# A change to a kernel

A Trainium2 kernel in raw Bass. Each change is traced through the code before it is run; then its result is given, and at the end why.

## The inputs

From the reference program:

~~~python
kernel_name = 'mk_conv_seq_d4_conv_nchw512_r2_d8dd5d'
~~~

The reference program's inputs, by name, type and shape:

~~~text
x: float32 [16, 256, 32, 32]
L0_conv_Wq: float32 [128, 256]
L0_conv_bq: float32 [128]
L0_conv_Wk: float32 [128, 256]
L0_conv_bk: float32 [128]
L0_conv_Wv: float32 [128, 256]
L0_conv_bv: float32 [128]
L0_conv_Wr: float32 [256, 128]
L0_conv_br: float32 [256]
L0_conv_gamma: float32 [256]
L0_conv_beta: float32 [256]
L0_conv_running_mean: float32 [256]
L0_conv_running_var: float32 [256]
L1_conv_gn_scale: float32 [256]
L1_conv_gn_bias: float32 [256]
L1_conv_w_qkv: float32 [768, 256]
L1_conv_b_qkv: float32 [768]
L1_conv_w_proj: float32 [256, 256]
L1_conv_b_proj: float32 [256]
L2_conv_norm1_w: float32 [256]
L2_conv_norm1_b: float32 [256]
L2_conv_kv_w: float32 [512, 256]
L2_conv_kv_b: float32 [512]
L2_conv_norm2_w: float32 [256]
L2_conv_norm2_b: float32 [256]
L2_conv_out_w: float32 [256, 256]
L2_conv_out_b: float32 [256]
L3_conv_bias: float32 [256]
L3_conv_up_filter: float32 [12]
L3_conv_down_filter: float32 [12]
~~~

## The kernel

This version passes the check below. Parts that the changes do not touch are left out, as marked.

~~~python
from contextlib import ExitStack
import concourse.bass as bass
from concourse import mybir
ALU = mybir.AluOpType
ACT = mybir.ActivationFunctionType
AX_X = mybir.AxisListType.X
F32 = mybir.dt.float32
F32R = mybir.dt.float32r
B, C, H, W = 16, 256, 32, 32
P = 128
CT = C // P
N = H * W
HALF = N // 2
NT = N // P
CR = C // 2
Q4 = 4
HEADS, DH = 8, 32
GROUPS4 = HEADS // Q4
UNITS = GROUPS4 * 2
STACK = 3 * DH
EPS = 1e-5
UPH = 2 * H
UPT = UPH // 2
TAPS = 12
REACH = 3
WIN = 2 * REACH + 1
ROOT2 = float(2.0 ** 0.5)
SLOPE = 0.2
VEC = {}
# ... lines 30 to 33 left out
NVEC = sum(n for _, n in VEC.values())
LEAD = 2
STEPS = UNITS * NT
SIDE = {
# ... lines 38 to 48 left out
OF_B, OF_J = ("q1", "k1", "v1"), ("l0", "corr", "soft", "av", "wr", "stats1", "norm1", "q0", "k0", "v0")
FIRST = [name for names in SIDE.values() for name in names if name.startswith(OF_J)]
def beside(n, i, j):
    for name in SIDE.get(n, ()):
        if name == "copy_x" or name.startswith(OF_B) or (i is not None and not name.startswith(OF_J)) \
                or (j is not None and name.startswith(OF_J)):
            yield name
START = 1
class Signal:
    def __init__(self, sem, per_image, size=1):
        self.sem, self.per_image, self.size = sem, per_image, size
    def __call__(self, image, k):
        image, away = image if isinstance(image, tuple) else (image, 0)
        return image * (self.per_image * self.size) + ((away * self.per_image + k) * self.size + START)
def number(image):
    return image[0] + image[1] if isinstance(image, tuple) else image
def chain_kernel(nc, x, weights, vectors, rows, filters, consts, out):
    with ExitStack() as ctx:
        def sb(name, shape, dt=F32, over=None):
            return (over or ctx).enter_context(nc.sbuf_tensor(name, shape, dt))
        looped = []
        def signal(name, per_image, size=1):
            made = Signal(ctx.enter_context(nc.semaphore(name)), per_image, size)
            if per_image:
                looped.append(made)
            return made
        ps = ctx.enter_context(nc.psum_tensor("ps", [P, 8, HALF], F32))
# ... lines 76 to 105 left out
        pick = sb("pick", [8 * Q4, 4, P])
        spare = sb("spare", [P, 1])
        xn1 = sb("xn1", [P, CT, N])
        ks = sb("ks", [P, HEADS, N], F32R)
        qs = sb("qs", [P, UNITS, Q4, HALF], F32R)
        vo = sb("vo", [P, NT, HEADS, DH])
        stat = sb("stat", [P, 2, 4 * Q4])
        rsum = sb("rsum", [P, 4 * Q4])
        mrow = sb("mrow", [4 * Q4, P], F32R)
        srow = sb("srow", [8 * Q4, 2, P])
        prob = sb("prob", [P, 2, Q4, HALF])
        recs = sb("recs", [P, HALF])
        att1 = sb("att1", [P, GROUPS4, N])
# ... lines 119 to 152 left out
        def v(name, i=0):
            at = VEC[name][0]
            return vec[:, at + i:at + i + 1]
        def vv(name):
            at, n = VEC[name]
            return vec[:, at:at + n]
        def both(at=6):
            return ps[:, at:at + 2, :].rearrange("p a n -> p (a n)")
        def gn_ps(n):
            return ps[:, 7 if n == 2 else 6, 0:2 * CT].rearrange("p (c s) -> p c s", s=2)
        consts_in = signal("consts_in", 0)
        prep_v = signal("prep_v", 0)
        prep_p = signal("prep_p", 0)
# ... lines 166 to 189 left out
        stack_ok = [signal(f"stack_ok{g}", 6 * Q4, 16) for g in range(GROUPS4)]
        v1_mm = signal("v1_mm", 2)
        v1_ok = signal("v1_ok", 4)
        max_mm = signal("max_mm", STEPS * 2)
        max_ok = signal("max_ok", STEPS * 2)
        sum_ok = signal("sum_ok", STEPS * 2)
        rec_ok = signal("rec_ok", UNITS)
        row_mm = signal("row_mm", UNITS)
        row_ok = signal("row_ok", UNITS * 2)
        row_in = signal("row_in", UNITS, 16)
# ... lines 200 to 202 left out
        spread_mm = signal("spread_mm", UNITS)
        spread_ok = signal("spread_ok", UNITS)
# ... lines 205 to 241 left out
                 (pick, consts["pick"]),
                 (up_h, filters["up_h"]), (up_w, filters["up_w"]), (dn_h, filters["dn_h"]), (dn_w, filters["dn_w"])]
        PREP_V = 27
        PREP_P = 4
        def periods(eng, first, period, last):
            first()
            period(0, None, 1)
            with eng.Fori(1, B - 1) as b:
                period((b, 0), (b, -1), (b, 1))
            period(B - 1, B - 2, None)
            last(B - 1)
        def copied(eng, n, *images):
            if n % 4 or not isinstance(images[0], tuple):
                return images
            register = eng.alloc_register(f"image_at_step{n}")
            eng.reg_mov(register, images[0][0])
            copy = eng.snap(register, min_val=1, max_val=B - 2)
            return [(copy, away) for _, away in images]
        def row_step(n, j):
            if n % NT != NT - 1 - LEAD:
                return None
            u = n // NT + 1
            return u if u < UNITS else (0 if j is not None else None)
        block = ctx.enter_context(nc.Block())
        @block.sync
        def _(sp):
            for made in looped:
                sp.sem_inc(made.sem, START)
            for dst, src in loads:
                sp.dma_start(dst[:, 0:WIN] if dst is dn_h else dst[tuple(slice(None) for _ in dst.shape)], src).then_inc(consts_in.sem, 16)
            def load(j):
                for ct in range(CT):
                    sp.dma_start(xb[:, ct, :], x[number(j), ct * P:(ct + 1) * P, :]).then_inc(x_in.sem, 16)
            def copy_x(b, i, j):
                if i is not None:
                    sp.wait_ge(xn2_ok.sem, xn2_ok(i, 2))
                sp.dma_start(xa[:, :, :], xb[:, :, :]).then_inc(xa_in.sem, 16)
                if j is not None:
                    sp.wait_ge(xa_in.sem, xa_in(b, 1))
                    load(j)
            def stack(b, before, g, part):
                sp.wait_ge(hi1_ok.sem, hi1_ok(b, 2 * g + part + 1))
                sp.wait_ge(lo1_ok.sem, lo1_ok(b, 2 * g + part + 1))
                if before is not None:
                    sp.wait_ge(s_mm.sem, s_mm(before, STEPS * Q4 // 2 * (g + 1)))
                for h in range(Q4):
                    for r, of in enumerate(((hi1, lo1, hi1), (hi1, hi1, lo1))[part]):
# ... lines 289 to 296 left out
                              .then_inc(stack_ok[g].sem, 16)
            def rows_in(b, u):
                sp.wait_ge(row_ok.sem, row_ok(b, 2 * u + 1))
                sp.dma_start(qs[STACK:STACK + 1, u, :, :].bitcast(F32), mrow[:, :].bitcast(F32))\
                    .then_inc(row_in.sem, 16)
            def store(i, ct):
                sp.wait_ge(o3_ok.sem, o3_ok(i, ct + 1))
                sp.dma_start(out[number(i), ct * P:(ct + 1) * P, :], o3[:, ct, :]).then_inc(stored.sem, 16)
            def side(name, b, i, j):
                if name == "copy_x":
                    copy_x(b, i, j)
                elif name in ("q1", "k1"):
                    stack(b, i, 1, int(name == "k1"))
                elif name in ("q0", "k0"):
                    stack(j, b, 0, int(name == "k0"))
                elif name in ("dn03", "dn13"):
                    store(i, int(name[2]))
            def first():
                load(0)
                for name in FIRST:
                    side(name, None, None, 0)
                rows_in(0, 0)
            def period(b, i, j):
                for n in range(STEPS):
                    b, i, j = copied(sp, n, b, i, j)
                    if n and row_step(n - 1, j) is not None:
                        u = row_step(n - 1, j)
                        rows_in(b if u else j, u)
                    for name in [*beside(2 * n, i, j), *beside(2 * n + 1, i, j)]:
                        side(name, b, i, j)
            def last(i):
                for names in SIDE.values():
                    for name in names:
                        if not name.startswith(OF_B + OF_J) and name != "copy_x":
                            side(name, None, i, None)
            periods(sp, first, period, last)
            sp.wait_ge(stored.sem, stored(B, 0))
        @block.gpsimd
        def _(pool):
            pool.memset(minus_half[:, :], -0.5).then_inc(prep_p.sem, 1)
            pool.wait_ge(prep_p.sem, 1)
            pool.memset(ks[STACK:STACK + 1, :, :].bitcast(F32), 1.0).then_inc(prep_p.sem, 1)
            pool.wait_ge(prep_p.sem, 2)
            pool.wait_ge(consts_in.sem, 16 * len(loads))
            pool.tensor_scalar(inv0[:, :], vv("var"), EPS, None, ALU.add).then_inc(prep_p.sem, 1)
            pool.wait_ge(prep_p.sem, 3)
            pool.tensor_tensor(inv0[:, :], inv0[:, :], minus_half[:, :], ALU.pow).then_inc(prep_p.sem, 1)
            def side(name, b, i, j):
                if name in ("norm1a", "norm2a", "norm3a"):
                    n = int(name[4]) - 1
                    pool.wait_ge(gn_v[n].sem, gn_v[n](j if n == 0 else i, 9))
                    pool.tensor_tensor(rstd[:, n, :], gve[:, n, :], minus_half[:, :], ALU.pow).then_inc(gn_p[n].sem, 1)
            def first():
                for name in FIRST:
                    side(name, None, None, 0)
            def period(b, i, j):
                for n in range(STEPS):
                    b, i, j = copied(pool, n, b, i, j)
                    for name in [*beside(2 * n, i, j), *beside(2 * n + 1, i, j)]:
                        side(name, b, i, j)
            def last(i):
                for names in SIDE.values():
                    for name in names:
                        if not name.startswith(OF_B + OF_J):
                            side(name, None, i, None)
            periods(pool, first, period, last)
        @block.vector
        def _(dve):
            dve.wait_ge(consts_in.sem, 16 * len(loads))
            dve.wait_ge(prep_p.sem, PREP_P)
            done = 0
            def prepared(ins):
                nonlocal done
                done += 1
                ins.then_inc(prep_v.sem, 1)
# ... lines 372 to 389 left out
            def stepper(n, i, k):
                def step(ins):
                    nonlocal k
                    k += 1
                    ins.then_inc(gn_v[n].sem, 1)
                def last():
                    dve.wait_ge(gn_v[n].sem, gn_v[n](i, k))
                return step, last
# ... lines 398 to 431 left out
            def apply_norm(n, dst, src, ok):
                for ct in range(CT):
                    dve.tensor_scalar(dst[:, ct, :], src[:, ct, :], ga[:, n, ct:ct + 1], gb[:, n, ct:ct + 1],
                                      ALU.mult, ALU.add).then_inc(ok.sem, 1)
            def turn(j, m):
                dst, pattern = ((qT0, "p (h w) -> p h w"), (kT0, "p (h w) -> p h w"), (vT0, "p (h w) -> p w h"))[m]
                dve.wait_ge(l0_sb.sem, l0_sb(j, m + 1))
                dve.transpose(dst[:, :, :], slots0[:, m % 2, :].rearrange(pattern, h=H)).then_inc(tr0.sem, 1)
# ... lines 440 to 447 left out
            def weights0(j):
                dve.wait_ge(exp0.sem, exp0(j, 1))
                dve.transpose(pT0, e0).then_inc(pT0_ok.sem, 1)
                dve.tensor_reduce(sum0[:, :], e0, AX_X, ALU.add).then_inc(sum0_ok.sem, 1)
                dve.wait_ge(sum0_ok.sem, sum0_ok(j, 1))
                dve.reciprocal(sum0[:, :], sum0[:, :]).then_inc(sum0_ok.sem, 1)
            def result0(j):
                dve.wait_ge(sum0_ok.sem, sum0_ok(j, 2))
                dve.wait_ge(av0.sem, av0(j, 1))
                dve.tensor_tensor(y0, ps[:, 6:8, :].rearrange("p a (c n) -> p (a c) n", n=32),
                                  sum0[:, :].unsqueeze(2).to_broadcast([P, 32, 32]), ALU.mult).then_inc(y0_ok.sem, 1)
                dve.wait_ge(y0_ok.sem, y0_ok(j, 1))
                dve.transpose(yc0[:, :, :].rearrange("p h w -> p w h"),
                              y0.rearrange("p c w -> p w c")).then_inc(yc0_ok.sem, 1)
            def residual0(j, ct):
                dve.wait_ge(wr_mm.sem, wr_mm(j, ct + 1))
                dve.scalar_tensor_tensor(out=xb[:, ct, :], in0=both(), scalar=inv0[:, ct:ct + 1], in1=xb[:, ct, :],
                                         op0=ALU.mult, op1=ALU.add).then_inc(res0.sem, 1)
                dve.wait_ge(res0.sem, res0(j, ct + 1))
                dve.tensor_scalar(xb[:, ct, :], xb[:, ct, :], add0[:, ct:ct + 1], None, ALU.add).then_inc(x1_ok.sem, 1)
            def low(b, g, part):
                k = 2 * g + part
                dve.wait_ge(hi1_ok.sem, hi1_ok(b, k + 1))
                dve.scalar_tensor_tensor(out=lo1[:, part, :], in0=both(), scalar=v("b_qk", k),
                                         in1=hi1[:, part, :].bitcast(F32), op0=ALU.add, op1=ALU.subtract)\
                    .then_inc(lo1_ok.sem, 1)
            def values_in(b, g):
                dve.wait_ge(v1_mm.sem, v1_mm(b, g + 1))
                for m in range(2):
                    dve.tensor_tensor(vo[:, 4 * m:4 * m + 4, g * Q4:(g + 1) * Q4, 0:DH],
                                      ps[:, 6 + m, :].rearrange("p (s h d) -> p s h d", s=4, d=DH),
                                      rowc[:, g * P:(g + 1) * P].rearrange("p (s h d) -> p s h d", s=1, d=DH)
                                      .to_broadcast([P, 4, Q4, DH]), ALU.add).then_inc(v1_ok.sem, 1)
            def max_steps(b, m, pair):
                k = 4 * (2 * (m % 2) + pair) + m % NT // 2
                dve.wait_ge(max_mm.sem, max_mm(b, 2 * m + pair + 1))
                dve.tensor_reduce(stat[:, 0, k:k + 1], both(2), AX_X, ALU.max, negate=True).then_inc(max_ok.sem, 1)
            def sums_in(b, u):
                dve.wait_ge(sum_ok.sem, sum_ok(b, 2 * NT * (u + 1)))
                dve.reciprocal(stat[:, 1, :], rsum[:, :]).then_inc(rec_ok.sem, 1)
            def rows_turned(b, u):
                dve.wait_ge(row_mm.sem, row_mm(b, u + 1))
                dve.wait_ge(row_in.sem, row_in(b, u))
                dve.tensor_copy(mrow[:, :], ps[0:4 * Q4, 2, 0:P]).then_inc(row_ok.sem, 1)
                dve.wait_ge(spread_mm.sem, spread_mm(b, u - 1))
                dve.tensor_copy(srow[:, u % 2, :], ps[0:8 * Q4, 2, 0:P]).then_inc(row_ok.sem, 1)
            def reciprocals_in(b, u):
                dve.wait_ge(spread_mm.sem, spread_mm(b, u + 1))
                dve.wait_ge(att_ok.sem, att_ok(b, u))
                dve.tensor_copy(recs[:, :], ps[:, 5, :]).then_inc(spread_ok.sem, 1)
            def normalise(b, u):
                g, th = u // 2, u % 2
                dve.wait_ge(av_mm.sem, av_mm(b, (u + 1) * NT))
                dve.wait_ge(spread_ok.sem, spread_ok(b, u + 1))
                dve.tensor_tensor(att1[:, g, th * HALF:(th + 1) * HALF], ps[:, 4, :], recs[:, :],
                                  ALU.mult).then_inc(att_ok.sem, 1)
            def residual1(i, ct):
                dve.wait_ge(proj_mm.sem, proj_mm(i, ct + 1))
                dve.wait_ge(xa_in.sem, xa_in(i, 1))
                dve.scalar_tensor_tensor(out=xa[:, ct, :], in0=both(), scalar=v("b_proj", ct), in1=xa[:, ct, :],
                                         op0=ALU.add, op1=ALU.add).then_inc(x2_ok.sem, 1)
            def kv_in(i, m):
                if m == 0:
                    dve.memset(v2[:, :, C:C + 1], 1.0).then_inc(ones2.sem, 1)
                for t in (2 * m, 2 * m + 1):
                    dve.wait_ge(kv_mm.sem, kv_mm(i, t + 1))
                    dve.tensor_tensor(k2[:, t, :], ps[:, 6 + t % 2, 0:C], rowc[:, C:2 * C], ALU.add).then_inc(kv_ok.sem, 1)
                    dve.tensor_tensor(v2[:, t, 0:C], ps[:, 6 + t % 2, C:2 * C], rowc[:, 2 * C:3 * C],
                                      ALU.add).then_inc(kv_ok.sem, 1)
            def k_maxima(i, b, m):
                if m == 0:
# ... lines 519 to 523 left out
            def q_maxima(m):
                at = slice(4 * m, 4 * m + 4)
                dve.tensor_reduce(rmx[:, at], k2[:, at, :], AX_X, ALU.max, negate=True).then_inc(rmx_ok.sem, 1)
            def k_maxima_joined(i):
                dve.wait_ge(cmt_mm.sem, cmt_mm(i, 1))
                dve.tensor_reduce(cmc[:, :], ps[:, 6, 0:C].rearrange("p (a n) -> p a n", a=CT), AX_X, ALU.max)\
                    .then_inc(cmc_ok.sem, 1)
            def spread_in(i):
                dve.wait_ge(cmb_mm.sem, cmb_mm(i, 1))
                dve.tensor_copy(cmx[:, :], ps[:, 7, 0:C]).then_inc(cmb_ok.sem, 1)
            def k_less_max(i, m):
                at = slice(4 * m, 4 * m + 4)
                dve.wait_ge(cmb_ok.sem, cmb_ok(i, 1))
                dve.wait_ge(qe_ok.sem, qe_ok(i, 4 * m + 4))
                dve.tensor_tensor(k2[:, at, :], k2[:, at, :], cmx[:, :].unsqueeze(1).to_broadcast([P, 4, C]),
                                  ALU.subtract).then_inc(ksub.sem, 1)
# ... lines 540 to 546 left out
            def context_in(i, ct):
                dve.wait_ge(ctx_mm.sem, ctx_mm(i, ct + 1))
                dve.reciprocal(crec[:, ct:ct + 1], ps[:, 6 + ct, C:C + 1]).then_inc(crec_ok.sem, 1)
                dve.wait_ge(crec_ok.sem, crec_ok(i, ct + 1))
                dve.tensor_scalar(ctx2[:, ct, :], ps[:, 6 + ct, 0:C], crec[:, ct:ct + 1], None,
                                  ALU.mult).then_inc(ctx_ok.sem, 1)
            def q_turned(i, m):
                for hf in range(2):
                    dve.wait_ge(qt_mm.sem, qt_mm(i, 2 * m + hf + 1))
                    dve.tensor_copy(qc[:, m, hf * HALF:(hf + 1) * HALF], ps[:, 6 + hf, :]).then_inc(qc_ok.sem, 1)
            def z_in(i, m):
                dve.wait_ge(z_mm.sem, z_mm(i, m + 1))
                dve.tensor_tensor(z3[:, 2 * m:2 * m + 2, :], ps[:, 6 + m % 2, :].rearrange("p (s c) -> p s c", s=2),
                                  b_z[:, :].unsqueeze(1).to_broadcast([P, 2, C]), ALU.add).then_inc(z_ok.sem, 1)
            def leaky(i, f):
                dve.wait_ge(relu_ok.sem, relu_ok(i, f + 1))
                tile = up3[:, 4 * (f % 8):4 * (f % 8) + 4, :].rearrange("p s c -> p (s c)")
                dve.scalar_tensor_tensor(out=tile, in0=ps[:, 6 + f % 2, :], scalar=SLOPE * ROOT2, in1=tile,
                                         op0=ALU.mult, op1=ALU.add).then_inc(up_ok.sem, 1)
# ... lines 566 to 639 left out
            def first():
                for name in FIRST:
                    side(name, None, None, 0)
                for m in range(NT):
                    max_steps(0, m, 0)
                    max_steps(0, m, 1)
                sums_in(0, 0)
                rows_turned(0, 0)
                for m in range(NT, NT + LEAD):
                    max_steps(0, m, 0)
                    max_steps(0, m, 1)
            def period(b, i, j):
                for n in range(STEPS):
                    b, i, j = copied(dve, n, b, i, j)
                    if n and row_step(n - 1, j) is not None:
                        u = row_step(n - 1, j)
                        sums_in(b if u else j, u)
                        rows_turned(b if u else j, u)
                    for pair in range(2):
                        m = n + NT + LEAD
                        if m < STEPS:
                            max_steps(b, m, pair)
                        elif j is not None:
                            max_steps(j, m - STEPS, pair)
                        of, u = (b, n // NT - 1) if n else (i, UNITS - 1)
                        if n % NT == 0 and of is not None:
                            if pair == 0:
                                reciprocals_in(of, u)
                            else:
                                normalise(of, u)
                        for name in beside(2 * n + pair, i, j):
                            side(name, b, i, j)
            def last(i):
                reciprocals_in(i, UNITS - 1)
                normalise(i, UNITS - 1)
                for names in SIDE.values():
                    for name in names:
                        if not name.startswith(OF_B + OF_J):
                            side(name, None, i, None)
            periods(dve, first, period, last)
        @block.scalar
        def _(act):
            act.wait_ge(consts_in.sem, 16 * len(loads))
            act.wait_ge(prep_v.sem, PREP_V + 1)
            def exponentials(b, i, n, pair):
                for h in (2 * pair, 2 * pair + 1):
                    k = Q4 * n + h
                    if h == 0:
                        if n > 0:
                            act.wait_ge(av_mm.sem, av_mm(b, n - 1))
                        elif i is not None:
                            act.wait_ge(av_mm.sem, av_mm(i, STEPS - 1))
                    act.wait_ge(s_mm.sem, s_mm(b, k + 1))
                    act.activation(prob[:, n % 2, h, :], ps[:, k % 2, :], ACT.Exp).then_inc(p_ok.sem, 1)
            def sums(b, m, pair):
                k = 4 * (2 * (m % 2) + pair) + m % NT // 2
                act.wait_ge(max_ok.sem, max_ok(b, 2 * m + pair + 1))
                act.activation(both(2), both(2), ACT.Exp, bias=stat[:, 0, k:k + 1], accum_out=rsum[:, k:k + 1])\
                    .then_inc(sum_ok.sem, 1)
            def qkv0(j, b, m):
                act.wait_ge(l0_mm.sem, l0_mm(j, m + 1))
                if m == 0 and b is not None:
                    act.wait_ge(stack_ok[1].sem, stack_ok[1](b, 6 * Q4))
                if m == 2:
                    act.wait_ge(tr0.sem, tr0(j, 1))
                act.activation(slots0[:, m % 2, :], both(), ACT.Identity, bias=v(("bq", "bk", "bv")[m]))\
                    .then_inc(l0_sb.sem, 1)
            def high(b, g, part):
                k = 2 * g + part
                act.wait_ge(qk1_mm.sem, qk1_mm(b, k + 1))
                if g == 1:
                    act.wait_ge(stack_ok[0].sem, stack_ok[0](b, 6 * Q4))
                act.activation(hi1[:, part, :], both(), ACT.Identity, bias=v("b_qk", k)).then_inc(hi1_ok.sem, 1)
            def side(name, b, i, j):
                digit = int(name[-1]) if name[-1].isdigit() else None
                if name in ("l0q", "l0k", "l0v"):
                    qkv0(j, b, "qkv".index(name[2]))
                elif name == "soft1":
                    act.wait_ge(sub0.sem, sub0(j, 1))
                    act.activation(e0, e0, ACT.Exp).then_inc(exp0.sem, 1)
                elif name in ("q0", "k0"):
                    high(j, 0, int(name == "k0"))
                elif name in ("q1", "k1"):
                    high(b, 1, int(name == "k1"))
                elif name in ("qe0", "qe1"):
                    act.wait_ge(rmx_ok.sem, rmx_ok(i, digit + 1))
                    for t in range(4 * digit, 4 * digit + 4):
                        act.activation(qe[:, t, :], k2[:, t, :], ACT.Exp, bias=rmx[:, t:t + 1],
                                       accum_out=qsum[:, t:t + 1]).then_inc(qe_ok.sem, 1)
                elif name in ("kexp0", "kexp1"):
                    at = slice(4 * digit, 4 * digit + 4)
                    act.wait_ge(ksub.sem, ksub(i, digit + 1))
                    act.activation(k2[:, at, :], k2[:, at, :], ACT.Exp).then_inc(ke_ok.sem, 1)
                elif name in ("o20", "o21"):
                    act.wait_ge(o2_mm.sem, o2_mm(i, digit + 1))
                    act.activation(o2[:, digit, :], both(), ACT.Copy).then_inc(o2_ok.sem, 1)
                elif name == "norm3b":
                    act.wait_ge(gn_v[2].sem, gn_v[2](i, 12))
                    for ct in range(CT):
                        act.activation(o2[:, ct, :], o2[:, ct, :], ACT.Gelu, bias=gb[:, 2, ct:ct + 1],
                                       scale=ga[:, 2, ct:ct + 1]).then_inc(g2_ok.sem, 1)
                elif name.startswith("up"):
                    for f in (2 * digit, 2 * digit + 1):
                        act.wait_ge(up_mm.sem, up_mm(i, f + 1))
                        act.activation(up3[:, 4 * (f % 8):4 * (f % 8) + 4, :].rearrange("p s c -> p (s c)"),
                                       ps[:, 6 + f % 2, :], ACT.Relu, scale=(1.0 - SLOPE) * ROOT2)\
                            .then_inc(relu_ok.sem, 1)
                elif name in ("dn03", "dn13"):
                    ct = int(name[2])
                    act.wait_ge(dn_mm.sem, dn_mm(i, ct + 1))
                    act.activation(o3[:, ct, :], both(), ACT.Copy).then_inc(o3_ok.sem, 1)
            def first():
                for name in FIRST:
                    side(name, None, None, 0)
                for m in range(NT + LEAD):
                    sums(0, m, 0)
                    sums(0, m, 1)
            def period(b, i, j):
                for n in range(STEPS):
                    b, i, j = copied(act, n, b, i, j)
                    for pair in range(2):
                        exponentials(b, i, n, pair)
                        m = n + NT + LEAD
                        if m < STEPS:
                            sums(b, m, pair)
                        elif j is not None:
                            sums(j, m - STEPS, pair)
                        for name in beside(2 * n + pair, i, j):
                            side(name, b, i, j)
            def last(i):
                for names in SIDE.values():
                    for name in names:
                        if not name.startswith(OF_B + OF_J):
                            side(name, None, i, None)
            periods(act, first, period, last)
        @block.tensor
        def _(pe):
            pe.wait_ge(consts_in.sem, 16 * len(loads))
            pe.wait_ge(prep_p.sem, PREP_P)
            pe.wait_ge(prep_v.sem, PREP_V + 1)
            def product(dst, pairs):
                for n, (lhsT, rhs) in enumerate(pairs):
                    ins = pe.matmul(dst, lhsT, rhs, start=(n == 0), stop=(n == len(pairs) - 1))
                return ins
            def both_halves(weights, src, signal):
                for hf in range(2):
                    ins = product(ps[:, 6 + hf, :], [(w, s[:, hf * HALF:(hf + 1) * HALF]) for w, s in zip(weights, src)])
                ins.then_inc(signal.sem, 1)
            def channel_tiles(t):
                return [t[:, ct, :] for ct in range(CT)]
            def average(n, i, matrix):
                pe.wait_ge(gn_v[n].sem, gn_v[n](i, 5))
                pe.matmul(gn_ps(n), matrix[:, :], mv[:, n, :, :], start=True, stop=True).then_inc(gn_mm[n].sem, 1)
            def logits(b, n, pair, i):
                u, s = n // NT, n % NT
                for h in (2 * pair, 2 * pair + 1):
                    k = Q4 * n + h
                    if k >= 2:
                        pe.wait_ge(p_ok.sem, p_ok(b, k - 1))
                    elif i is not None:
                        pe.wait_ge(p_ok.sem, p_ok(i, STEPS * Q4 + k - 1))
                    if s == 0 and h == 0:
                        pe.wait_ge(row_in.sem, row_in(b, u + 1))
                    pe.matmul(ps[:, k % 2, :], ks[0:STACK + 1, (u // 2) * Q4 + h, s * P:(s + 1) * P],
                              qs[0:STACK + 1, u, h, :], start=True, stop=True).then_inc(s_mm.sem, 1)
            def max_products(b, m, pair, i=None):
                u, s = m // NT, m % NT
                if m in (0, STEPS // 2) and pair == 0:
                    pe.wait_ge(stack_ok[u // 2].sem, stack_ok[u // 2](b, 6 * Q4))
                if m or pair:
                    pe.wait_ge(sum_ok.sem, sum_ok(b, 2 * m + pair))
                elif i is not None:
                    pe.wait_ge(sum_ok.sem, sum_ok(i, 2 * STEPS))
                head = 2 * (s % 2) + pair
                for e in range(2):
                    ins = pe.matmul(ps[:, 2 + e, :], qs[0:STACK, u, head, (s // 2) * P:(s // 2 + 1) * P],
                                    ks[0:STACK, (u // 2) * Q4 + head, e * HALF:(e + 1) * HALF],
                                    start=True, stop=True)
                ins.then_inc(max_mm.sem, 1)
            def rows(b, u):
                pe.wait_ge(rec_ok.sem, rec_ok(b, u + 1))
                pe.transpose(ps[0:8 * Q4, 2, 0:P], stat[:, :, :].rearrange("p a k -> p (a k)"), ident[:, :])\
                  .then_inc(row_mm.sem, 1)
            def rows_gone(b, u):
                pe.wait_ge(row_ok.sem, row_ok(b, 2 * u + 2))
            def values(b, n, i=None):
                u, s = n // NT, n % NT
                pe.wait_ge(p_ok.sem, p_ok(b, Q4 * n + Q4))
                if s == 0 and n > 0:
                    pe.wait_ge(att_ok.sem, att_ok(b, u))
                elif n == 0 and i is not None:
                    pe.wait_ge(att_ok.sem, att_ok(i, UNITS))
                for h in range(Q4):
                    ins = pe.matmul(ps[DH * h:DH * h + DH, 4, :], vo[:, s, (u // 2) * Q4 + h, :],
                                    prob[:, n % 2, h, :], start=(s == 0), stop=(s == NT - 1))
                ins.then_inc(av_mm.sem, 1)
            def spread(b, u):
                pe.wait_ge(spread_ok.sem, spread_ok(b, u))
                for t in range(4):
                    ins = pe.matmul(ps[:, 5, t * P:(t + 1) * P], pick[:, t, :], srow[:, u % 2, :], start=True, stop=True)
                ins.then_inc(spread_mm.sem, 1)
            def qkv0(b, i, j, m):
                if m == 0:
                    pe.wait_ge(x_in.sem, x_in(j, 2))
                    if i is not None:
                        pe.wait_ge(cmb_ok.sem, cmb_ok(i, 1))
                    elif b is not None:
                        pe.wait_ge(v1_ok.sem, v1_ok(b, 4))
                else:
                    pe.wait_ge(l0_sb.sem, l0_sb(j, m))
                both_halves([wq0[:, kt, m * CR:(m + 1) * CR] for kt in range(CT)], channel_tiles(xb), l0_mm)
            def one_column(bank):
                pe.matmul(ps[:, bank, 0:1], ident[:, :], ident[:, 0:1], start=True, stop=True)
            def scores0(j, q):
# ... lines 854 to 925 left out
            def maxima_turned(i):
                pe.wait_ge(cmx_ok.sem, cmx_ok(i, CT))
                for ct in range(CT):
                    ins = pe.transpose(ps[:, 6, ct * P:(ct + 1) * P], cmx[:, ct * P:(ct + 1) * P], ident[:, :])
                ins.then_inc(cmt_mm.sem, 1)
            def maxima_spread(i):
                pe.wait_ge(cmc_ok.sem, cmc_ok(i, 1))
                for ct in range(CT):
                    ins = pe.matmul(ps[:, 7, ct * P:(ct + 1) * P], cmc[:, ct:ct + 1].to_broadcast([P, P]),
                                    ident[:, :], start=True, stop=True)
                ins.then_inc(cmb_mm.sem, 1)
# ... lines 937 to 1012 left out
            def side(name, b, i, j):
                digit = int(name[-1]) if name[-1].isdigit() else None
                if name in ("l0q", "l0k", "l0v"):
                    qkv0(b, i, j, "qkv".index(name[2]))
                elif name.startswith("corr"):
                    scores0(j, digit)
                elif name.startswith("av"):
                    values0(i, j, digit)
                elif name in ("wr0", "wr1"):
                    wr(i, j, digit)
                elif name == "norm1a":
                    if i is not None:
                        pe.wait_ge(o2_ok.sem, o2_ok(i, 2))
                    average(0, j, avg8)
                elif name in ("q0", "k0"):
                    qk1(j, i, 0, int(name == "k0"))
                elif name in ("q1", "k1"):
                    qk1(b, i, 1, int(name == "k1"))
                elif name == "v0":
                    v1(j, i, 0)
                elif name == "v1":
                    v1(b, i, 1)
                elif name in ("proj0", "proj1"):
                    proj(b, i, digit)
                elif name == "norm2a":
                    if b is not None:
                        pe.wait_ge(v1_ok.sem, v1_ok(b, 4))
                    average(1, i, avg16)
                elif name == "norm3a":
                    if j is not None:
                        pe.wait_ge(lo1_ok.sem, lo1_ok(j, 1))
                    average(2, i, avg16)
                elif name.startswith("kv"):
                    kv(i, digit)
                elif name == "kmaxT":
                    maxima_turned(i)
                elif name == "spread":
                    maxima_spread(i)
                elif name in ("context0", "context1"):
                    context(i, j, digit)
                elif name in ("qT0", "qT1"):
                    q_turned(i, j, digit)
                elif name in ("o20", "o21"):
                    o2_product(i, j, digit)
                elif name.startswith("z"):
                    z_product(i, j, digit)
                elif name.startswith("up"):
                    for f in (2 * digit, 2 * digit + 1):
                        up(i, f)
                elif name.startswith("dn"):
                    down(i, int(name[2]), digit)
            def first():
                for name in FIRST:
                    side(name, None, None, 0)
                for m in range(NT):
                    max_products(0, m, 0)
                    max_products(0, m, 1)
                rows(0, 0)
                rows_gone(0, 0)
                for m in range(NT, NT + LEAD):
                    max_products(0, m, 0)
                    max_products(0, m, 1)
            def period(b, i, j):
                for n in range(STEPS):
                    b, i, j = copied(pe, n, b, i, j)
                    for pair in range(2):
                        logits(b, n, pair, i)
                        if pair == 0 and n and row_step(n - 1, j) is not None:
                            u = row_step(n - 1, j)
                            rows(b if u else j, u)
                            rows_gone(b if u else j, u)
                        m = n + NT + LEAD
                        if m < STEPS:
                            max_products(b, m, pair)
                        elif j is not None:
                            max_products(j, m - STEPS, pair, b)
                        if pair == 0 and (n or i is not None):
                            of, before = (b, n - 1) if n else (i, STEPS - 1)
                            if n % NT == 0:
                                spread(of, before // NT)
                            values(of, before, i)
                        for name in beside(2 * n + pair, i, j):
                            side(name, b, i, j)
            def last(i):
                spread(i, UNITS - 1)
                values(i, STEPS - 1)
                for names in SIDE.values():
                    for name in names:
                        if not name.startswith(OF_B + OF_J):
                            side(name, None, i, None)
            periods(pe, first, period, last)
def kernel(x, **w):
# ... lines 1105 to 1107 left out
    def tiles(a):
        a = np.asarray(a)
        return np.ascontiguousarray(a.reshape(-1, P, a.shape[-1]).transpose(1, 0, 2))
    def toeplitz(taps, index):
        padded = np.concatenate([np.asarray(taps)[::-1], np.zeros(1, np.float32)])
        return padded[np.where((index >= 0) & (index < TAPS), index, TAPS)]
# ... lines 1114 to 1154 left out
    ap = {k: nc.dram_tensor("in_" + k, t.shape, mybir.dt.from_np(t.dtype), kind="ExternalInput").ap()
          for k, t in arrays.items()}
    out = nc.dram_tensor("out", (B, C, N), F32, kind="ExternalOutput").ap()
# ... lines 1158 to 1161 left out
~~~

## The check

Each version is built for the chip and then run in the instruction-level simulator with its race detector on. The run must end, and the outputs must be finite and agree with the reference within bounds. A version can fail by a data race, a semaphore race, a deadlock, NaN or inf, wrong values, a read of memory that it has not written, or a refusal by the build. The simulator fills memory that was never written with NaN and refuses most reads of bytes that still belong to an earlier tile.

## Change 1, to the kernel above

~~~diff
--- before.py
+++ after.py
@@ -109,10 +109,13 @@
         ks = sb("ks", [P, HEADS, N], F32R)
         qs = sb("qs", [P, UNITS, Q4, HALF], F32R)
         vo = sb("vo", [P, NT, HEADS, DH])
+        mxh = sb("mxh", [P, 4 * Q4, 2])
+        sumh = sb("sumh", [P, 2, 4 * Q4, 2])
+        apart = sb("apart", [P, 4 * Q4, 2])
+        rsum = sb("rsum", [P, 4 * Q4])
         stat = sb("stat", [P, 2, 4 * Q4])
-        rsum = sb("rsum", [P, 4 * Q4])
         mrow = sb("mrow", [4 * Q4, P], F32R)
-        srow = sb("srow", [8 * Q4, 2, P])
+        srow = sb("srow", [8 * Q4, P])
         prob = sb("prob", [P, 2, Q4, HALF])
         recs = sb("recs", [P, HALF])
         att1 = sb("att1", [P, GROUPS4, N])
@@ -190,10 +193,12 @@
         stack_ok = [signal(f"stack_ok{g}", 6 * Q4, 16) for g in range(GROUPS4)]
         v1_mm = signal("v1_mm", 2)
         v1_ok = signal("v1_ok", 4)
-        max_mm = signal("max_mm", STEPS * 2)
-        max_ok = signal("max_ok", STEPS * 2)
-        sum_ok = signal("sum_ok", STEPS * 2)
-        rec_ok = signal("rec_ok", UNITS)
+        max_mm = signal("max_mm", STEPS * Q4)
+        max_ok = signal("max_ok", STEPS * Q4)
+        sum_ok = signal("sum_ok", STEPS * Q4)
+        join_v = signal("join_v", UNITS * 2)
+        apart_ok = signal("apart_ok", UNITS)
+        rec_ok = signal("rec_ok", UNITS * 3)
         row_mm = signal("row_mm", UNITS)
         row_ok = signal("row_ok", UNITS * 2)
         row_in = signal("row_in", UNITS, 16)
@@ -242,7 +247,8 @@
                  (pick, consts["pick"]),
                  (up_h, filters["up_h"]), (up_w, filters["up_w"]), (dn_h, filters["dn_h"]), (dn_w, filters["dn_w"])]
         PREP_V = 27
-        PREP_P = 4
+        PREP_P = 5
+        MAX_BANKS = (2, 3, 5)
         def periods(eng, first, period, last):
             first()
             period(0, None, 1)
@@ -257,11 +263,10 @@
             eng.reg_mov(register, images[0][0])
             copy = eng.snap(register, min_val=1, max_val=B - 2)
             return [(copy, away) for _, away in images]
-        def row_step(n, j):
-            if n % NT != NT - 1 - LEAD:
-                return None
-            u = n // NT + 1
-            return u if u < UNITS else (0 if j is not None else None)
+        def spread_bank(t):
+            return MAX_BANKS[(Q4 * NT * (t % UNITS) + 2) % 3]
+        def turn_at(n):
+            return (n - 1) // NT + 1 if n % NT == NT - LEAD else None
         block = ctx.enter_context(nc.Block())
         @block.sync
         def _(sp):
@@ -297,7 +302,7 @@
                               .then_inc(stack_ok[g].sem, 16)
             def rows_in(b, u):
                 sp.wait_ge(row_ok.sem, row_ok(b, 2 * u + 1))
-                sp.dma_start(qs[STACK:STACK + 1, u, :, :].bitcast(F32), mrow[:, :].bitcast(F32))\
+                sp.dma_start(qs[STACK:STACK + 1, u % UNITS, :, :].bitcast(F32), mrow[:, :].bitcast(F32))\
                     .then_inc(row_in.sem, 16)
             def store(i, ct):
                 sp.wait_ge(o3_ok.sem, o3_ok(i, ct + 1))
@@ -319,9 +324,9 @@
             def period(b, i, j):
                 for n in range(STEPS):
                     b, i, j = copied(sp, n, b, i, j)
-                    if n and row_step(n - 1, j) is not None:
-                        u = row_step(n - 1, j)
-                        rows_in(b if u else j, u)
+                    t = turn_at(n)
+                    if t is not None and (t < UNITS or j is not None):
+                        rows_in(b, t)
                     for name in [*beside(2 * n, i, j), *beside(2 * n + 1, i, j)]:
                         side(name, b, i, j)
             def last(i):
@@ -337,9 +342,11 @@
             pool.wait_ge(prep_p.sem, 1)
             pool.memset(ks[STACK:STACK + 1, :, :].bitcast(F32), 1.0).then_inc(prep_p.sem, 1)
             pool.wait_ge(prep_p.sem, 2)
+            pool.memset(stat[:, :, :], 1.0).then_inc(prep_p.sem, 1)
+            pool.wait_ge(prep_p.sem, 3)
             pool.wait_ge(consts_in.sem, 16 * len(loads))
             pool.tensor_scalar(inv0[:, :], vv("var"), EPS, None, ALU.add).then_inc(prep_p.sem, 1)
-            pool.wait_ge(prep_p.sem, 3)
+            pool.wait_ge(prep_p.sem, 4)
             pool.tensor_tensor(inv0[:, :], inv0[:, :], minus_half[:, :], ALU.pow).then_inc(prep_p.sem, 1)
             def side(name, b, i, j):
                 if name in ("norm1a", "norm2a", "norm3a"):
@@ -480,21 +487,35 @@
                                       .to_broadcast([P, 4, Q4, DH]), ALU.add).then_inc(v1_ok.sem, 1)
             def max_steps(b, m, pair):
                 k = 4 * (2 * (m % 2) + pair) + m % NT // 2
-                dve.wait_ge(max_mm.sem, max_mm(b, 2 * m + pair + 1))
-                dve.tensor_reduce(stat[:, 0, k:k + 1], both(2), AX_X, ALU.max, negate=True).then_inc(max_ok.sem, 1)
-            def sums_in(b, u):
-                dve.wait_ge(sum_ok.sem, sum_ok(b, 2 * NT * (u + 1)))
+                for e in range(2):
+                    at = Q4 * m + 2 * pair + e
+                    dve.wait_ge(max_mm.sem, max_mm(b, at + 1))
+                    dve.tensor_reduce(mxh[:, k, e:e + 1], ps[:, MAX_BANKS[at % 3], :], AX_X, ALU.max,
+                                      negate=True).then_inc(max_ok.sem, 1)
+            def maxima_joined(b, t):
+                dve.wait_ge(max_ok.sem, max_ok(b, Q4 * NT * (t + 1)))
+                dve.wait_ge(row_mm.sem, row_mm(b, t))
+                dve.tensor_tensor(stat[:, 0, :].bitcast(F32R), mxh[:, :, 0], mxh[:, :, 1], ALU.min).then_inc(join_v.sem, 1)
+                dve.wait_ge(join_v.sem, join_v(b, 2 * t + 1))
+                dve.tensor_tensor(apart[:, :, :], stat[:, 0, :].unsqueeze(2).to_broadcast([P, 4 * Q4, 2]), mxh[:, :, :],
+                                  ALU.subtract).then_inc(join_v.sem, 1)
+            def sums_joined(b, t):
+                dve.wait_ge(row_mm.sem, row_mm(b, t + 1))
+                dve.wait_ge(apart_ok.sem, apart_ok(b, t + 1))
+                dve.tensor_tensor(apart[:, :, :], apart[:, :, :], sumh[:, t % 2, :, :], ALU.mult).then_inc(rec_ok.sem, 1)
+                dve.wait_ge(rec_ok.sem, rec_ok(b, 3 * t + 1))
+                dve.tensor_tensor(rsum[:, :], apart[:, :, 0], apart[:, :, 1], ALU.add).then_inc(rec_ok.sem, 1)
+                dve.wait_ge(rec_ok.sem, rec_ok(b, 3 * t + 2))
                 dve.reciprocal(stat[:, 1, :], rsum[:, :]).then_inc(rec_ok.sem, 1)
-            def rows_turned(b, u):
-                dve.wait_ge(row_mm.sem, row_mm(b, u + 1))
-                dve.wait_ge(row_in.sem, row_in(b, u))
+            def rows_turned(b, t):
+                dve.wait_ge(row_mm.sem, row_mm(b, t + 1))
+                dve.wait_ge(row_in.sem, row_in(b, t))
                 dve.tensor_copy(mrow[:, :], ps[0:4 * Q4, 2, 0:P]).then_inc(row_ok.sem, 1)
-                dve.wait_ge(spread_mm.sem, spread_mm(b, u - 1))
-                dve.tensor_copy(srow[:, u % 2, :], ps[0:8 * Q4, 2, 0:P]).then_inc(row_ok.sem, 1)
+                dve.tensor_copy(srow[:, :], ps[0:8 * Q4, 2, 0:P]).then_inc(row_ok.sem, 1)
             def reciprocals_in(b, u):
                 dve.wait_ge(spread_mm.sem, spread_mm(b, u + 1))
                 dve.wait_ge(att_ok.sem, att_ok(b, u))
-                dve.tensor_copy(recs[:, :], ps[:, 5, :]).then_inc(spread_ok.sem, 1)
+                dve.tensor_copy(recs[:, :], ps[:, spread_bank(u + 1), :]).then_inc(spread_ok.sem, 1)
             def normalise(b, u):
                 g, th = u // 2, u % 2
                 dve.wait_ge(av_mm.sem, av_mm(b, (u + 1) * NT))
@@ -643,34 +664,36 @@
                 for m in range(NT):
                     max_steps(0, m, 0)
                     max_steps(0, m, 1)
-                sums_in(0, 0)
+                maxima_joined(0, 0)
                 rows_turned(0, 0)
+                sums_joined(0, 0)
                 for m in range(NT, NT + LEAD):
                     max_steps(0, m, 0)
                     max_steps(0, m, 1)
             def period(b, i, j):
                 for n in range(STEPS):
                     b, i, j = copied(dve, n, b, i, j)
-                    if n and row_step(n - 1, j) is not None:
-                        u = row_step(n - 1, j)
-                        sums_in(b if u else j, u)
-                        rows_turned(b if u else j, u)
+                    t = turn_at(n)
+                    if t is not None:
+                        if t < UNITS or j is not None:
+                            maxima_joined(b, t)
+                        rows_turned(b, t)
                     for pair in range(2):
                         m = n + NT + LEAD
                         if m < STEPS:
                             max_steps(b, m, pair)
                         elif j is not None:
                             max_steps(j, m - STEPS, pair)
+                        if t is not None and pair == 0:
+                            reciprocals_in(b, t - 1)
+                        elif t is not None and (t < UNITS or j is not None):
+                            sums_joined(b, t)
                         of, u = (b, n // NT - 1) if n else (i, UNITS - 1)
-                        if n % NT == 0 and of is not None:
-                            if pair == 0:
-                                reciprocals_in(of, u)
-                            else:
-                                normalise(of, u)
+                        if n % NT == 0 and pair == 0 and of is not None:
+                            normalise(of, u)
                         for name in beside(2 * n + pair, i, j):
                             side(name, b, i, j)
             def last(i):
-                reciprocals_in(i, UNITS - 1)
                 normalise(i, UNITS - 1)
                 for names in SIDE.values():
                     for name in names:
@@ -693,9 +716,15 @@
                     act.activation(prob[:, n % 2, h, :], ps[:, k % 2, :], ACT.Exp).then_inc(p_ok.sem, 1)
             def sums(b, m, pair):
                 k = 4 * (2 * (m % 2) + pair) + m % NT // 2
-                act.wait_ge(max_ok.sem, max_ok(b, 2 * m + pair + 1))
-                act.activation(both(2), both(2), ACT.Exp, bias=stat[:, 0, k:k + 1], accum_out=rsum[:, k:k + 1])\
-                    .then_inc(sum_ok.sem, 1)
+                for e in range(2):
+                    at = Q4 * m + 2 * pair + e
+                    bank = MAX_BANKS[at % 3]
+                    act.wait_ge(max_ok.sem, max_ok(b, at + 1))
+                    act.activation(ps[:, bank, :], ps[:, bank, :], ACT.Exp, bias=mxh[:, k, e:e + 1],
+                                   accum_out=sumh[:, m // NT % 2, k, e:e + 1]).then_inc(sum_ok.sem, 1)
+            def halves(b, t):
+                act.wait_ge(join_v.sem, join_v(b, 2 * t + 2))
+                act.activation(apart[:, :, :], apart[:, :, :], ACT.Exp).then_inc(apart_ok.sem, 1)
             def qkv0(j, b, m):
                 act.wait_ge(l0_mm.sem, l0_mm(j, m + 1))
                 if m == 0 and b is not None:
@@ -754,11 +783,16 @@
                 for m in range(NT + LEAD):
                     sums(0, m, 0)
                     sums(0, m, 1)
+                    if m == NT - 1:
+                        halves(0, 0)
             def period(b, i, j):
                 for n in range(STEPS):
                     b, i, j = copied(act, n, b, i, j)
                     for pair in range(2):
                         exponentials(b, i, n, pair)
+                        t = turn_at(n)
+                        if t is not None and pair == 0 and (t < UNITS or j is not None):
+                            halves(b, t)
                         m = n + NT + LEAD
                         if m < STEPS:
                             sums(b, m, pair)
@@ -806,22 +840,33 @@
                 u, s = m // NT, m % NT
                 if m in (0, STEPS // 2) and pair == 0:
                     pe.wait_ge(stack_ok[u // 2].sem, stack_ok[u // 2](b, 6 * Q4))
-                if m or pair:
-                    pe.wait_ge(sum_ok.sem, sum_ok(b, 2 * m + pair))
-                elif i is not None:
-                    pe.wait_ge(sum_ok.sem, sum_ok(i, 2 * STEPS))
                 head = 2 * (s % 2) + pair
                 for e in range(2):
-                    ins = pe.matmul(ps[:, 2 + e, :], qs[0:STACK, u, head, (s // 2) * P:(s // 2 + 1) * P],
-                                    ks[0:STACK, (u // 2) * Q4 + head, e * HALF:(e + 1) * HALF],
-                                    start=True, stop=True)
-                ins.then_inc(max_mm.sem, 1)
-            def rows(b, u):
-                pe.wait_ge(rec_ok.sem, rec_ok(b, u + 1))
+                    k = Q4 * m + 2 * pair + e
+                    if k >= 3:
+                        pe.wait_ge(sum_ok.sem, sum_ok(b, k - 2))
+                    elif i is not None:
+                        pe.wait_ge(sum_ok.sem, sum_ok(i, STEPS * Q4 - (1, 0, 2)[k]))
+                    if k % (Q4 * NT) == 2 and (u > 0 or i is not None):
+                        pe.wait_ge(spread_ok.sem, spread_ok(b, u))
+                    pe.matmul(ps[:, MAX_BANKS[k % 3], :], qs[0:STACK, u, head, (s // 2) * P:(s // 2 + 1) * P],
+                              ks[0:STACK, (u // 2) * Q4 + head, e * HALF:(e + 1) * HALF],
+                              start=True, stop=True).then_inc(max_mm.sem, 1)
+            def turn(b, t, joined=True):
+                if joined:
+                    pe.wait_ge(sum_ok.sem, sum_ok(b, Q4 * NT * (t + 1)))
+                    pe.wait_ge(join_v.sem, join_v(b, 2 * t + 1))
+                else:
+                    pe.wait_ge(sum_ok.sem, sum_ok(b, Q4 * STEPS))
+                pe.wait_ge(rec_ok.sem, rec_ok(b, 3 * t))
                 pe.transpose(ps[0:8 * Q4, 2, 0:P], stat[:, :, :].rearrange("p a k -> p (a k)"), ident[:, :])\
                   .then_inc(row_mm.sem, 1)
-            def rows_gone(b, u):
-                pe.wait_ge(row_ok.sem, row_ok(b, 2 * u + 2))
+                pe.wait_ge(row_ok.sem, row_ok(b, 2 * t + 2))
+            def spread(t):
+                for a in range(4):
+                    ins = pe.matmul(ps[:, spread_bank(t), a * P:(a + 1) * P], pick[:, a, :], srow[:, :],
+                                    start=True, stop=True)
+                ins.then_inc(spread_mm.sem, 1)
             def values(b, n, i=None):
                 u, s = n // NT, n % NT
                 pe.wait_ge(p_ok.sem, p_ok(b, Q4 * n + Q4))
@@ -833,11 +878,6 @@
                     ins = pe.matmul(ps[DH * h:DH * h + DH, 4, :], vo[:, s, (u // 2) * Q4 + h, :],
                                     prob[:, n % 2, h, :], start=(s == 0), stop=(s == NT - 1))
                 ins.then_inc(av_mm.sem, 1)
-            def spread(b, u):
-                pe.wait_ge(spread_ok.sem, spread_ok(b, u))
-                for t in range(4):
-                    ins = pe.matmul(ps[:, 5, t * P:(t + 1) * P], pick[:, t, :], srow[:, u % 2, :], start=True, stop=True)
-                ins.then_inc(spread_mm.sem, 1)
             def qkv0(b, i, j, m):
                 if m == 0:
                     pe.wait_ge(x_in.sem, x_in(j, 2))
@@ -1067,8 +1107,7 @@
                 for m in range(NT):
                     max_products(0, m, 0)
                     max_products(0, m, 1)
-                rows(0, 0)
-                rows_gone(0, 0)
+                turn(0, 0)
                 for m in range(NT, NT + LEAD):
                     max_products(0, m, 0)
                     max_products(0, m, 1)
@@ -1077,10 +1116,10 @@
                     b, i, j = copied(pe, n, b, i, j)
                     for pair in range(2):
                         logits(b, n, pair, i)
-                        if pair == 0 and n and row_step(n - 1, j) is not None:
-                            u = row_step(n - 1, j)
-                            rows(b if u else j, u)
-                            rows_gone(b if u else j, u)
+                        t = turn_at(n)
+                        if pair == 0 and t is not None:
+                            turn(b, t, t < UNITS or j is not None)
+                            spread(t)
                         m = n + NT + LEAD
                         if m < STEPS:
                             max_products(b, m, pair)
@@ -1088,13 +1127,10 @@
                             max_products(j, m - STEPS, pair, b)
                         if pair == 0 and (n or i is not None):
                             of, before = (b, n - 1) if n else (i, STEPS - 1)
-                            if n % NT == 0:
-                                spread(of, before // NT)
                             values(of, before, i)
                         for name in beside(2 * n + pair, i, j):
                             side(name, b, i, j)
             def last(i):
-                spread(i, UNITS - 1)
                 values(i, STEPS - 1)
                 for names in SIDE.values():
                     for name in names:
~~~

### Trace

1. Hunks in order.
- Buffers: adds `mxh`, `sumh`, `apart`; moves `rsum`; `srow` loses its two-slot axis.
- Signals: `max_mm`, `max_ok`, `sum_ok` go from 64 to 128 per image. `join_v` has 8 and `apart_ok` 4 per image; `rec_ok` goes from 4 to 12.
- Constants: `PREP_P` becomes 5, `MAX_BANKS = (2, 3, 5)`. `row_step` is replaced by `spread_bank` and `turn_at`.
- sync: `rows_in(b, t)` with `u % UNITS`.
- gpsimd: a memset of `stat`; later waits renumbered.
- vector: `max_steps` per half, `maxima_joined`, `sums_joined`, `rows_turned` without its `spread_mm` wait, `reciprocals_in` from `spread_bank(u + 1)`; `first`, `period` and `last` reordered.
- scalar: `sums` per half, new `halves`.
- tensor: `max_products` per half with a new `spread_ok` wait, `turn` for `rows`/`rows_gone`, `spread(t)` moved beside `turn`.

2. Preparation counts. The pool increments are `minus_half` 1, `ks` 2, `stat` 3, `tensor_scalar` 4, `pow` 5. The waits are 1, 2, 3, 4, and `PREP_P = 5` matches. VectorE and TensorE both wait for 5, so the first transpose finds `stat[:, 1, :]` written with 1.0. Growth is 128 + 256 + 128 bytes per partition, less 512 for `srow`, so it is nil.

3. Operand legality. The memset, the joins and the reciprocal work in SBUF. The maximum reads one PSUM bank, and the exponential works in place in fp32 on one bank. The transpose writes 32 partitions by 128 columns of bank 2. `apart` and `mxh` have the same [128, 16, 2] shape, and `mxh[:, :, 0]` is a stepped SBUF read on VectorE. No GpSimd operand is in PSUM. Nothing printed here is illegal.

4. Bank rotation in `max_products`. For k=0,1,2 the banks are 2,3,5. At k=3 (bank 2) the wait is `sum_ok(b, 1)`, which is sum 0 done. At k=31 (31 % 3 = 1, bank 3) the wait is `sum_ok(b, 29)`, which covers sum 28 in bank 3. Across images, 128 % 3 = 2: k=0 reuses the bank of 126 and waits for 127 sums, k=1 that of 127 and waits for 128, k=2 that of 125 and waits for 126. The tuple `(1, 0, 2)` is right, so rotation among the products is ordered.

5. Maxima and sums of unit 0, in `first`. VectorE makes 32 maxima, each after its own `max_mm`. ScalarE makes 32 sums, each after its `max_ok`, with bias `mxh[:, k, e:e + 1]`. Then `maxima_joined(0, 0)` waits for `max_ok(0, 32)` = 33 and `row_mm(0, 0)` = 1. The latter is met by `sp.sem_inc(made.sem, START)`. The two joins are separated by `join_v(0, 1)` = 2. Is `apart` raced by ScalarE? `halves(0, 0)` waits for `join_v(0, 2)` = 3, and `sums_joined` waits for `apart_ok(0, 1)`, so both sides are ordered.

6. First turn. `turn(0, 0)` waits for `sum_ok(0, 32)` = 33, `join_v(0, 1)` = 2 and `rec_ok(0, 0)` = 1. All come due. The transpose then raises `row_mm` to 2. `rows_turned(0, 0)` needs `row_mm` 2 and `row_in(0, 0)` = 1, which is the start value; its two copies raise `row_ok` to 3, and TensorE waits for `row_ok(0, 2)` = 3. `sums_joined(0, 0)` then overwrites row 1 of `stat` after `row_mm` 2. Its `sumh` inputs are ordered because TensorE issued the transpose after `sum_ok` 33. The first turn completes.

7. Next, TensorE runs m=8 in `first`, with u = 8 // 8 = 1 and i=None.
- pair 0, e=0: k=32, waits `sum_ok(0, 30)`, met. 32 % 32 = 0, so no further wait.
- pair 0, e=1: k=33, waits `sum_ok(0, 31)`, met.
- pair 1, e=0: k=34, waits `sum_ok(0, 32)`, met. Here 34 % 32 = 2 and u > 0, so `pe.wait_ge(spread_ok.sem, spread_ok(b, u))` runs with b=0, u=1: 0 * 4 + 1 + 1 = 2.

Who raises `spread_ok` from its start value of 1 to 2?

8. The printed increment is the copy in `reciprocals_in`. VectorE's `first` does not call it; its first call is `reciprocals_in(b, t - 1)` at t = `turn_at(6)` = 5 // 8 + 1 = 1, inside `period(0, None, 1)`, step 6. It needs `spread_mm(0, 1)` = 2, whose increment is in `spread(t)`, first called by TensorE at the same step 6. TensorE is still in `first`, blocked at k=34, and its stream is in order. The increment therefore depends on instructions behind the wait.

9. Do the other engines free it? VectorE after `sums_joined(0, 0)` runs `max_steps(0, 8, 0)` for k=32 and 33, then waits for `max_mm(0, 35)` = 36, which only product 34 raises. ScalarE completes sums 32 and 33, then waits for `max_ok(0, 35)`. SP passes `rows_in(0, 0)`, enters the period, and can at most wait for later row or side results. GpSimd only makes `rstd` powers. No printed line that any of them reaches before product 34 raises `spread_ok` from 1 to 2.

10. Might the count be meant for a schedule in which the spread precedes? `spread(t)` follows `turn(b, t)`, which needs all 32(t + 1) sums, so spread 1 comes after all of unit 1, k=32 to 63. The wait inside unit 1 asks for spread 1. That is circular whatever the timing. In later units the same one-unit lag repeats: unit 2 would ask for count 2 when only spread 1 has been issued.

11. The bank choice has the same lag. `spread_bank(1)` is (32 + 2) % 3 = 1, bank 3. After turn 1 at step 6 the next products are m=16, k=64, with 64 % 3 = 1, bank 3 too. Its waits are on `sum_ok` only, so it could overwrite the spread before `recs` is copied. This would be a fault, but it lies behind the stop at k=34 and is not reached.

12. Remaining places. `rows_in(b, 4)` writes `qs[..., 0]` while its semaphore index 4 of b is index 0 of the next image, so counts agree. `srow` without a slot axis is first rewritten at turn 1, also past the stop. Lines of `side`, `scores0`, `stats`, `qk1` and others are left out; the unchanged FIRST work precedes unit 0, and the verdict does not rest on it.

13. Weighing: the circular wait at k=34 in TensorE's `first` is met on every schedule, before the possible bank 3 overwrite. No race was found in the new accesses up to there. The forecast is that the run stops with TensorE waiting for `spread_ok` 2, VectorE for `max_mm` 36 and ScalarE for `max_ok` 36.

Verdict before the run: it deadlocks (chance of passing: 3 in 100).

### Result

The version deadlocked.

~~~text
DeadlockException: Deadlock detected!
simulate(): machine quiescent with 65 timeline(s) still parked — deadlock:
  core 0 I-184: parked on SemWait { wait: SyncWait { sync_type: semaphore, id: 131, ant_name: Some("hi1_ok"), wait_mode: sem_ge_imm, wait_value: Some(4), wait_reg: None }, receive_overhead_ns: 0 }
  core 0 I-3084: parked on SemWait { wait: SyncWait { sync_type: semaphore, id: 138, ant_name: Some("max_ok"), wait_mode: sem_ge_imm, wait_value: Some(36), wait_reg: None }, receive_overhead_ns: 8 }
  core 0 I-503: parked on SemWait { wait: SyncWait { sync_type: semaphore, id: 120, ant_name: Some("gn_v0"), wait_mode: sem_ge_imm, wait_value: Some(22), wait_reg: None }, receive_overhead_ns: 35 }
[cut]
~~~

## Trying a fix

Steps 7 to 10 found it: `max_ok` 36, the value that step 9 derived, is ScalarE behind product 34 and `spread_ok(b, u)`. The other message lines wait downstream; the message is cut. The count must become `u - 1`, and step 11's bank must follow unit t + 1.

~~~diff
--- before.py
+++ after.py
@@ -265,5 +265,5 @@
             return [(copy, away) for _, away in images]
         def spread_bank(t):
-            return MAX_BANKS[(Q4 * NT * (t % UNITS) + 2) % 3]
+            return MAX_BANKS[(Q4 * NT * ((t + 1) % UNITS) + 2) % 3]
         def turn_at(n):
             return (n - 1) // NT + 1 if n % NT == NT - LEAD else None
@@ -849,5 +849,5 @@
                         pe.wait_ge(sum_ok.sem, sum_ok(i, STEPS * Q4 - (1, 0, 2)[k]))
                     if k % (Q4 * NT) == 2 and (u > 0 or i is not None):
-                        pe.wait_ge(spread_ok.sem, spread_ok(b, u))
+                        pe.wait_ge(spread_ok.sem, spread_ok(b, u - 1))
                     pe.matmul(ps[:, MAX_BANKS[k % 3], :], qs[0:STACK, u, head, (s // 2) * P:(s // 2 + 1) * P],
                               ks[0:STACK, (u // 2) * Q4 + head, e * HALF:(e + 1) * HALF],
~~~

Product 34 of image 0 now asks for `spread_ok` 1, the start value. Product 66 asks for spread 1, already issued, in its own bank 2; products 64 and 65 use 3 and 5. Spreads 2, 3 and 4 take banks 5, 5 and 3, each again that of the third next product, across the image boundary too. No space is added. A fault in the later turns or the left-out lines is the remaining risk, and looks small. Chance of passing: 88 in 100.

The patched version passed the check.

The run confirms that the patched version ends and passes; it was not run on a chip. The patch cures the hang by asking for the spread already issued, and takes back no part of the change. The `spread_bank` line rests on counting alone, since no run tested it apart from the count. That `gn_v0` 22 is downstream rests partly on left-out lines. The printed lines show no other place to mend.

## Why change 1 failed

The rule comes from the code: a wait cannot be met by work queued behind it on its own engine. The count that guards a bank must also belong to the spread that was put in that bank. Before the change neither question arose in the printed lines: the spread had bank 5 to itself there, as the maximum products used banks 2 and 3, and TensorE awaited `spread_ok` only ahead of a later spread. A chip would hang too (not run).

The trace in hindsight. The forecast was right, by the right cause. Steps 7 to 10 decided it, and the printed ScalarE wait is the one predicted in steps 9 and 13. VectorE's wait for `max_mm` stays likely, since the message is cut. Step 12 set aside left-out lines; the result did not turn on them.

Step 11 says that the waits of product 64 are on `sum_ok` only, which is false: at m=16 and pair 0, `max_products` also waits for `stack_ok[1]`. That wait does not order the product after the copy into `recs`, since the products that feed the stack must stand before product 64 in TensorE's stream, and VectorE handles them before that copy. Step 11's second fault therefore holds by recount, but no run showed it, because it lay behind the stop. The patched version does not have it: its spread 1 lies in bank 2, guarded at product 66.

To carry over. When a change moves a producer within an engine's stream and puts a wait for its completion on other instructions of that stream, evaluate the wait at its first use and count the producer calls already issued. Check too that the guarded instruction uses the same PSUM bank as the data it must not overwrite.
